# A change to a kernel

A Trainium2 kernel in raw Bass. Each change is traced through the code before it is run; then its result is given, and at the end why.

## The inputs

From the reference program:

~~~python
kernel_name = 'mk_vit_tower_d2_tok_img768_r4_dcd939'
~~~

The reference program's inputs, by name, type and shape:

~~~text
x: float32 [8, 3, 128, 128]
L0_tok_W: float32 [192, 768]
L0_tok_b: float32 [192]
L0_attn_w_inp: float32 [1, 192, 576]
L0_attn_b_inp: float32 [576]
L0_attn_w_out: float32 [1, 192, 192]
L0_attn_b_out: float32 [192]
L0_attn_omega: float32 [16, 16]
L0_ffn_Wg: float32 [192, 4]
L0_ffn_bg: float32 [4]
L0_ffn_Wge: float32 [4, 192, 8]
L0_ffn_bge: float32 [4, 8]
L0_ffn_W1: float32 [32, 192, 768]
L0_ffn_b1: float32 [32, 768]
L0_ffn_W2: float32 [32, 768, 192]
L0_ffn_b2: float32 [32, 192]
L1_attn_Wq: float32 [192, 192]
L1_attn_bq: float32 [192]
L1_attn_Wk: float32 [192, 192]
L1_attn_bk: float32 [192]
L1_attn_Wv: float32 [192, 192]
L1_attn_bv: float32 [192]
L1_attn_Wo: float32 [192, 192]
L1_attn_bo: float32 [192]
L1_ffn_gate_weight: float32 [8, 192]
L1_ffn_gate_bias: float32 [8]
L1_ffn_w1: float32 [8, 128, 192]
L1_ffn_w2: float32 [8, 192, 128]
L1_ffn_w3: float32 [8, 128, 192]
L1_ffn_sw1: float32 [128, 192]
L1_ffn_sw2: float32 [192, 128]
L1_ffn_sw3: float32 [128, 192]
~~~

## The kernel

This version passes the check below. Parts that the changes do not touch are left out, as marked.

~~~python
import math
from contextlib import ExitStack, nullcontext
import numpy as np
import concourse.bass as bass
from concourse import mybir
F32 = mybir.dt.float32
I32 = mybir.dt.int32
U32 = mybir.dt.uint32
F16 = mybir.dt.float16
BF16 = mybir.dt.bfloat16
ALU = mybir.AluOpType
ACT = mybir.ActivationFunctionType
X = mybir.AxisListType.X
P = 128
NIMG, NCH, IMG, PATCH = 8, 3, 128, 16
SIDE = IMG // PATCH
SEQ = SIDE * SIDE
TOK = NIMG * SEQ
NT = TOK // P
IPT = P // SEQ
D = 192
DA, DB = P, D - P
PD = NCH * PATCH * PATCH
KP = PD // P
H, HD = 12, 16
HPAD = 32
HG = P // HPAD
HB = H // HG
NPAIR = H // 2
VW = HD + 1
LN_EPS = 1e-5
RFM_EPS = 1e-6
G, EG = 4, 8
NE = G * EG
# ... lines 35 to 47 stand in the diff
N1 = E1 + 1
BIG = 1.0e30
BANK = 512
# ... lines 51 to 57 stand in the diff
NCONST = _at
def shape_constants():
    c = np.zeros((P, NCONST), np.float32)
    def put(name, a):
        c[:, CONST[name][0]:CONST[name][1]] = a
    row = np.arange(P)
    pos = row % SEQ
    put("ident", np.eye(P))
    put("causal", np.arange(SEQ)[None, :] >= pos[:, None])
    put("future", -BIG * (np.arange(SEQ)[None, :] > pos[:, None]))
    half = D // 2
    freq = (1.0 / (np.float32(10000.0) ** (np.arange(half, dtype=np.float32) * np.float32(2.0) / np.float32(D)))).astype(np.float32)
    ang = pos.astype(np.float32)[:, None] * freq[None, :]
    put("rope_cos", turn_pairs_apart(np.repeat(np.cos(ang), 2, axis=1)))
# ... lines 72 to 85 stand in the diff
def columns(w, twice=False, bias=None):
    out = np.zeros((P, 2, w.shape[1]), np.float32)
    out[:, 0], out[0:DB, 1] = w[0:DA], w[DA:D]
    if twice:
        out[DB:P, 1] = w[DA:D]
    if bias is not None:
# ... lines 92 to 99 left out
def laid_out(i):
# ... lines 101 to 115 left out
    b1T = np.zeros((P, KH, NE + OVPAD), np.float32)
# ... lines 117 to 121 left out
    w1 = i["L0_ffn_W1"]
    w1_tail = w1[:, DA:D].reshape(NE, DB, 2, HID // 2).transpose(0, 2, 1, 3).reshape(NE, P, HID // 2)
    w2 = i["L0_ffn_W2"].reshape(NE, KH, P, D).transpose(0, 2, 1, 3).reshape(NE, P, KH * D)
    a["experts"] = np.ascontiguousarray(np.concatenate([w1[:, 0:DA], w1_tail, w2], axis=2))
    w1, w3, w2 = (np.concatenate([i["L1_ffn_s" + n][None], i["L1_ffn_" + n]]) for n in ("w1", "w3", "w2"))
# ... lines 127 to 130 left out
def vit_tower(nc, dram, consts, out, dbg=None):
    es = ExitStack()
    with es:
        def sb(name, shape, dt=F32):
            return es.enter_context(nc.sbuf_tensor(name, shape, dt))
        def sem(name):
            return es.enter_context(nc.semaphore(name))
        xn_rows = nc.dram_tensor("xn_rows", (TOK, XW), F32).ap()
        y_picks = nc.dram_tensor("y_picks", (PICKS * TOK, D), F32).ap()
        cst = sb("cst", [P, NCONST])
# ... lines 141 to 147 stand in the diff
        wtokT = sb("wtokT", [P, KP, D])
        def views(tile, *shapes):
            out, at = [], 0
            for shape in shapes:
                n = math.prod(shape)
                v = tile[:, at:at + n]
                out.append(v.rearrange("p (a b) -> p a b", a=shape[0]) if len(shape) == 2 else v)
                at += n
# ... lines 156 to 162 stand in the diff
        wqkT0, wv0, wo0 = views(attn0_w, (3, D + 1), (2, D), (2, D))
        wqkv1, wo1, bo1 = views(attn1_in, (2, 3 * D), (2, D), (D,))
        wroute, broute, b1T, gate_wT, gate_b = views(route_in, (2, G + NE), (G + NE,), (KH, NE + OVPAD), (2, E1), (E1,))
        b1_rows, b2_rows = expert_rows[:, 0:HID], expert_rows[:, HID:HID + D]
        wo, bo = [wo0, wo1], [bo0, bo1]
# ... lines 168 to 183 left out
        probs = sb("probs", [P, NT, H, SEQ])
# ... lines 185 to 201 left out
        group_gate = sb("group_gate", [P, 2, NT, G])
        comb = sb("comb", [P, NT, NE])
        combT = sb("combT", [NE, TOK])
        extra = sb("extra", [P, 1 + NE])
        extra_sum = sb("extra_sum", [P, 1 + NE])
# ... lines 207 to 232 stand in the diff
        chosen_1 = [pick_e[:, r, 0, :].rearrange("p (t e) -> p t e", t=NT) for r in range(2)]
        score_sum, cw = sb("score_sum", [P, NT]), sb("cw", [P, NT, E1])
        rope_swap = after_probs.rearrange("p (t n) -> p t n", t=NT)
        silu = after_probs[:, 0:2 * TOK].rearrange("p (b n) -> p b n", b=2)
        gated = after_probs[:, 2 * TOK:4 * TOK].rearrange("p (b n) -> p b n", b=2)
        ps = es.enter_context(nc.psum_tensor("ps", [P, 8, BANK], F32))
        x_in_dma = [sem(f"x_in_dma{t}") for t in range(NT)]
        wtok_dma, const_dma, attn0_rows_dma, attn0_dma, attn1_dma = sem("wtok_dma"), sem("const_dma"), sem("attn0_rows_dma"), sem("attn0_dma"), sem("attn1_dma")
        pads_zeroed, rows_zeroed = sem("pads_zeroed"), sem("rows_zeroed")
        embed_mm = sem("embed_mm")
        filler_ready = sem("filler_ready")
        h_ready, hb_ready = sem("h_ready"), sem("hb_ready")
        moments, deviation = sem("moments"), sem("deviation")
        sqrt_loaded = sem("sqrt_loaded")
        xn_ready, xnT_mm, xnT_sb = sem("xn_ready"), sem("xnT_mm"), sem("xnT_sb")
        omega_step, omega_sb = sem("omega_step"), sem("omega_sb")
        w_feat_mm, w_feat_sb = sem("w_feat_mm"), sem("w_feat_sb")
        v_mm, v_sb = sem("v_mm"), sem("v_sb")
        qk_mm, feat_centred, qk_pad_ready = sem("qk_mm"), sem("feat_centred"), sem("qk_pad_ready")
        rope_sum = sem("rope_sum")
        qk_padT_mm, qk_padT_sb = sem("qk_padT_mm"), sem("qk_padT_sb")
        scores_mm, scores_read, centred, probs_exp = sem("scores_mm"), sem("scores_read"), sem("centred"), sem("probs_exp")
        probsT_mm, probsT_sb = sem("probsT_mm"), sem("probsT_sb")
        att_mm, att_ready, attT_mm, attT_sb, proj_mm = sem("att_mm"), sem("att_ready"), sem("attT_mm"), sem("attT_sb"), sem("proj_mm")
        route_dma, xn_dma = sem("route_dma"), sem("xn_dma")
        logits_mm, chosen_ready, counts_mm, count_col_mm = sem("logits_mm"), sem("chosen_ready"), sem("counts_mm"), sem("count_col_mm")
        tables_ready, onehot_ready, ids_mm, ids_sb = sem("tables_ready"), sem("onehot_ready"), sem("ids_mm"), sem("ids_sb")
        pool_may = sem("pool_may")
        gates_centred, gates_exp, comb_ready = sem("gates_centred"), sem("gates_exp"), sem("comb_ready")
        extra_col_ready, extra_at_mm, ov_onehot_ready, ov_mm, tile_info_ready = (
            sem("extra_col_ready"), sem("extra_at_mm"), sem("ov_onehot_ready"), sem("ov_mm"), sem("tile_info_ready"))
# ... lines 264 to 272 stand in the diff
        gate_mm, score_ready = sem("gate_mm"), sem("score_ready")
        up1_mm, silu_done, gated_ready, down1_mm, summed = sem("up1_mm"), sem("silu_done"), sem("gated_ready"), sem("down1_mm"), sem("summed")
# ... lines 275 to 298 stand in the diff
                    with engine.If(tiles > r * STEPS):
                        body(r + ROUNDS, r, False, tiles)
                    engine.nop()
            return tiles
        block = es.enter_context(nc.Block())
        @block.sync
        def _(sp):
            for t in range(NT):
                sp.dma_start(patchesT[:, t].rearrange("p k n -> p (k n)"), dram["patches"][:, t * KP * P:(t + 1) * KP * P]).then_inc(x_in_dma[t], 16)
            sp.dma_start(attn0_rows[:, :], dram["attn0_rows"]).then_inc(attn0_rows_dma, 16)
# ... lines 309 to 336 stand in the diff
        @block.gpsimd
        def _(pool):
            pool.memset(qk_pad[:, :, :, HD:HPAD], 0.0).then_inc(pads_zeroed, 1)
            pool.memset(v_bd[:, :, :, :], 0.0).then_inc(pads_zeroed, 1)
            pool.memset(att[:, :, D:XW], 0.0).then_inc(pads_zeroed, 1)
# ... lines 342 to 349 left out
            pool.tensor_copy(place16[:, :], const("place")).then_inc(tables_ready, 1)
            pool.tensor_copy(ident16[:, :], ident).then_inc(mask_ready, 1)
            pool.tensor_copy(future16[:, :, :], const("future").unsqueeze(1).to_broadcast([P, HB, SEQ])).then_inc(mask_ready, 1)
            pool.tensor_copy(row_codes[:, :, :, 0], const("token").unsqueeze(2).to_broadcast([P, NT, NE])).then_inc(tables_ready, 1)
            pool.wait_ge(attn0_rows_dma, 16)
            for a in range(2):
                if a == 1:
                    pool.wait_ge(attn1_dma, 16)
# ... lines 358 to 360 left out
                for t in range(NT):
                    pool.wait_ge(h_ready, h_round * NT + t + 1)
                    pool.tensor_tensor(hb[:, t], h[:, t], bo[a][:, :], ALU.add).then_inc(hb_ready, 1)
                if a == 0:
                    def gather(i, u, first=False):
                        tile, x_u = i * STEPS + u, u % RING
                        pool.wait_ge(ids_sb, tile + 1)
                        if not (first and u < RING):
                            pool.wait_ge(rowsT_mm, tile - RING + 1)
                        pool.sem_inc(pool_may, 1)
                        pool.indirect_dma_start(out=x_rows[:, x_u, :], out_offset=None, in_=xn_rows,
                                                in_offset=bass.IndirectOffsetOnAxis(ap=row_ids[:, u % STEPS, 0:1], axis=0),
                                                bounds_check=TOK - 1, oob_is_err=False).then_inc(x_dma[x_u], 16)
                    def send(i, ov_round, first, tiles):
                        for u in range(STEPS):
                            with where_tile(pool, tiles, ov_round, u):
                                with where_tile(pool, tiles, ov_round, u + IDS_AHEAD):
                                    gather(i, u + IDS_AHEAD)
                                pool.wait_ge(y_ready, i * STEPS + u + 1)
# ... lines 380 to 395 left out
        def _(act):
# ... lines 397 to 422 left out
            def features_turned(t):
                act.wait_ge(qk_padT_mm, t + 1)
                bank = TURN_BANK[0][t]
                act.activation(qk_padT[:, t].rearrange("p (b j) n -> p b (j n)", b=2), ps[:, bank:bank + 2, 0:HB * P], ACT.Identity,
                               bias=const("rfm_eps")).then_inc(qk_padT_sb, 1)
            def values_out(a, halves):
                act.wait_ge(v_mm, 2 * (a + 1))
                for g in halves:
                    for q in range(2):
                        rows = slice(q * SEQ, (q + 1) * SEQ)
# ... lines 433 to 445 left out
            def attention_1():
                for t in range(NT):
                    act.wait_ge(qk_mm, NT + t + 1)
                    act.copy(turned[:, t], ps[:, t, 0:2 * D]).then_inc(qk_sb, 1)
                for t in range(NT):
                    act.wait_ge(qk_padT_mm, NT + t + 1)
                    bank = TURN_BANK[1][t]
                    act.copy(qk_padT[:, t].rearrange("p (b j) n -> p b (j n)", b=2), ps[:, bank:bank + 2, 0:HB * P]).then_inc(qk_padT_sb, 1)
                def exponents(t):
                    act.wait_ge(centred, t + 1)
                    act.activation(probs[:, t].rearrange("p h k -> p (h k)"), probs[:, t].rearrange("p h k -> p (h k)"),
                                   ACT.Exp, scale=float(HD) ** -0.5).then_inc(probs_exp, 1)
                def probs_turned(t):
                    act.wait_ge(probsT_mm, t + 1)
                    bank = OUT_BANK[t]
                    act.copy(probsT[:, t].rearrange("p (b j) n -> p b (j n)", b=2), ps[:, bank:bank + 2, 0:HB * P]).then_inc(probsT_sb, 1)
# ... lines 462 to 475 left out
            act.activation(gates[:, 1, :], gates[:, 1, :], ACT.Exp).then_inc(gates_exp, 1)
            def gelus(i, ov_round, first, tiles):
                for u in range(STEPS):
                    tile = i * STEPS + u
# ... lines 480 to 495 stand in the diff
            turned_tokens(3)
            act.wait_ge(gate_mm, 1)
            act.activation(score[:, :, :].rearrange("p (t b) e -> p b t e", b=2), ps[:, 4:8:2, 0:NT // 2 * E1].rearrange("p b (t e) -> p b t e", e=E1),
                           ACT.Sigmoid).then_inc(score_ready, 1)
            def silus(n, u, first=False):
# ... lines 501 to 511 left out
        def _(pe):
            def keep_busy(n, bank, cols=2 * P):
                for _ in range(n):
                    nc.tensor.matmul(ps[:, bank, 0:cols], filler[:, 0:P], filler[:, 0:cols], start=True, stop=True)
# ... lines 516 to 549 left out
            def values_with_bias_row(wv):
                w = wv.rearrange("p c (j q d) -> p c q j d", q=2, d=HD)
                values_main(w)
                rows = slice(0, DB + 1)
# ... lines 554 to 584 left out
            def scores_by_key(t):
                for j in range(HB):
                    for b in range(IPT):
                        for i in range(HG):
                            rows, cols, half = slice(i * HPAD, (i + 1) * HPAD), slice(b * SEQ, (b + 1) * SEQ), slice(i % 2 * SEQ, (i % 2 + 1) * SEQ)
# ... lines 590 to 592 left out
            def attention_0():
                pe.wait_ge(w_feat_sb, 4)
                rows = slice(0, DB + 1)
# ... lines 596 to 629 left out
            def attention_1():
# ... lines 631 to 639 left out
                def scores(t):
# ... lines 641 to 643 left out
                    bank, at = t // 2 * HG, t % 2 * (BANK // 2)
                    for i in range(HG):
                        nc.tensor.matmul(ps[:, bank + i, at:at + HB * SEQ], ident16[:, :], future16[:, :, :].rearrange("p j k -> p (j k)"), start=True, stop=False, skip_group_check=True)
                    for i in range(HG):
                        for j in range(HB):
                            for b in range(IPT):
                                rows, cols = slice(i * HPAD, (i + 1) * HPAD), slice(b * SEQ, (b + 1) * SEQ)
# ... lines 651 to 697 left out
            for t in range(NT):
                rows = slice(t % 2 * DB, (t % 2 + 1) * DB)
# ... lines 700 to 704 left out
            nc.tensor.matmul(seen[:, 0:NT], const("before"), chosen[:, :, :], start=True, stop=False)
# ... lines 706 to 710 left out
            for t in range(NT):
                last = nc.tensor.matmul(ps[0:NE, 6, 0:1], chosen[:, t, :], const("ones", P, 1), start=(t == 0), stop=(t == NT - 1))
            last.then_inc(count_col_mm, 1)
            def ids_in(i, step, ov_round=None):
                tile, b = i * STEPS + step, step % 2
# ... lines 716 to 724 stand in the diff
                pe.wait_ge(x_dma[x_u], 16 * (i * (STEPS // RING) + u // RING + 1))
# ... lines 726 to 778 stand in the diff
            rows_in(0, 1)
# ... lines 780 to 788 stand in the diff
            pe.wait_ge(pick_diag_ready, NT)
            for t in range(NT):
                pe.wait_ge(y_back_dma[t], 16)
                for k in range(PICKS):
                    last = nc.tensor.matmul(ps[:, 2 * t, 0:D], pick_diag[:, k, t, :], y_back[:, t, k, :], start=False, stop=(k == PICKS - 1))
                last.then_inc(picks_mm, 1)
            turn_tokens(2)
            pe.wait_ge(attn1_dma, 16)
            for t in range(NT):
                rows, cols = slice(0, DB + 1), slice(t * P, (t + 1) * P)
                pe.wait_ge(xnT_sb, 2 * NT + (NT if t == 3 else t + 1))
                nc.tensor.matmul(ps[:, t, 0:2 * D], xnT[:, 0, cols], wqkv1[:, 0, 0:2 * D], start=True, stop=False)
                nc.tensor.matmul(ps[:, t, 0:2 * D], xnT[rows, 1, cols], wqkv1[rows, 1, 0:2 * D], start=False, stop=True).then_inc(qk_mm, 1)
# ... lines 802 to 804 left out
            pe.wait_ge(ffn_dma, 16)
# ... lines 806 to 810 left out
            for t in range(NT):
                rows = slice(t % 2 * DB, (t % 2 + 1) * DB)
                last = nc.tensor.matmul(gate_out(t), xnT[rows, 1, t * P:(t + 1) * P], gate_wT[rows, 1, :], start=False, stop=True, skip_group_check=True)
            last.then_inc(gate_mm, 1)
            def up1(n, u, first=False):
# ... lines 816 to 820 left out
                for m in range(2):
                    rows = slice(m * DB, (m + 1) * DB)
# ... lines 823 to 845 left out
        def _(dve):
            steps = [0]
            def step(ins):
                steps[0] += 1
                ins.then_inc(dve_step, 1)
                return steps[0]
            def after(n):
                dve.wait_ge(dve_step, n)
# ... lines 854 to 905 left out
            def values_out(a, halves):
                dve.wait_ge(v_mm, 2 * (a + 1))
                for g in halves:
                    for q in range(2):
                        rows = slice(q * SEQ, (q + 1) * SEQ)
# ... lines 911 to 927 left out
            def top2(jobs):
                def each(ins):
                    after([step(ins(*job)) for job in jobs][-1])
                for r in range(2):
                    src = (lambda v, rest: rest) if r else (lambda v, rest: v)
# ... lines 933 to 954 left out
            dve.tensor_tensor(chosen[:, :, :].rearrange(by_group, g=G), sel_e[:, :, :], by_expert(sel_g[:, :, :]), ALU.mult).then_inc(chosen_ready, 1)
            dve.tensor_tensor(gates[:, 1, :], best[:, 1, :], best[:, 0, :], ALU.subtract).then_inc(gates_centred, 1)
            dve.wait_ge(tables_ready, 2)
            codes = row_codes[:, :, :, 1].rearrange(by_group, g=G)
# ... lines 959 to 961 left out
            step(dve.memset(extra[:, 0:1], 0.0))
            dve.wait_ge(counts_mm, 1)
            count, place = ps[:, 7, NT * NE:(NT + 1) * NE], ps[:, 7, 0:NT * NE].rearrange("p (t e) -> p t e", t=NT)
            after(step(dve.scalar_tensor_tensor(out=home_place[:, :, :], in0=place, scalar=1.0, in1=chosen[:, :, :], op0=ALU.add, op1=ALU.mult)))
            after(codes_done)
            def mark(i, step_, ov_round=None):
# ... lines 968 to 980 stand in the diff
                dve.wait_ge(ids_mm, tile + 1)
                if not (first and step_ < STEPS):
                    dve.wait_ge(y_dma[step_ % RING], 16 * (i * (STEPS // RING) + step_ // RING - 1))
                dve.tensor_tensor(row_ids[:, step_ % STEPS, :], ps[:, step_ % 2, 2 * P:2 * P + 2], const("no_row"), ALU.add).then_inc(ids_sb, 1)
            def rows_out(u):
                dve.tensor_copy(x_rowsT[:, u % 2], ps[:, u % 2, 0:2 * P].rearrange("p (c n) -> p c n", c=2)).then_inc(rowsT_sb, 1)
            mark(0, 0)
            for u in range(1, IDS_AHEAD):
# ... lines 989 to 1010 stand in the diff
            step(dve.tensor_tensor(extra_end[:, :], extra_at[:, :], extra_col[:, :], ALU.add))
            after(step(dve.tensor_scalar(ov_from[:, :], const("index", NE), extra_at[:, 0:1], None, ALU.is_ge)))
# ... lines 1013 to 1019 stand in the diff
                dve.wait_ge(gates_exp, 1)
                after(step(dve.tensor_scalar(gate_sum[:, :], gates[:, 1, :], 1.0, None, ALU.add)))
                after(step(dve.reciprocal(gates[:, 0, :], gate_sum[:, :])))
                after(step(dve.tensor_tensor(gates[:, 1, :], gates[:, 1, :], gates[:, 0, :], ALU.mult)))
# ... lines 1024 to 1030 left out
            def pick_diagonals(k):
                after(weighted[0])
                dve.tensor_tensor(pick_diag[:, k], ident.unsqueeze(1).to_broadcast([P, NT, P]),
                                  pick_w[:, k * NT:(k + 1) * NT].unsqueeze(2).to_broadcast([P, NT, P]), ALU.mult).then_inc(pick_diag_ready, 1)
            def combine_weights():
# ... lines 1036 to 1041 left out
                step(dve.tensor_tensor(group_gate[:, 0], group_gate[:, 0], group_gate[:, 1], ALU.add))
                after(step(dve.tensor_tensor(work[0], work[0], work[1], ALU.add)))
                dve.tensor_tensor(comb[:, :, :].rearrange(by_group, g=G), work[0], by_expert(group_gate[:, 0]), ALU.mult).then_inc(comb_ready, 1)
            def results(i, ov_round, first, tiles):
                for u in range(STEPS):
# ... lines 1047 to 1057 stand in the diff
                            pick_diagonals(u - 3)
                        dve.wait_ge(down_mm, i * STEPS + u + 1)
# ... lines 1060 to 1065 stand in the diff
                dve.tensor_tensor(h[:, t], ps[:, 2 * t, 0:D], h[:, t], ALU.add).then_inc(h_ready, 1)
                token_moments(2, t)
            layer_norm(2)
            def rotate(t):
                x2 = turned[:, t].rearrange("p (a h r e) -> p a h r e", a=2, r=2, e=HD // 2)
# ... lines 1071 to 1077 left out
                dve.tensor_tensor(qk_pad[:, t, :, 0:HD], fexp[:, t], rope_swap[:, t, 0:2 * D].rearrange("p (h f) -> p h f", f=HD), ALU.add).then_inc(qk_pad_ready, 1)
            def centre(t):
                dve.wait_ge(scores_mm, NT + t // 2 * 2 + 2)
                bank, at = t // 2 * HG, t % 2 * (BANK // 2)
                src = ps[:, bank:bank + HG, at:at + HB * SEQ].rearrange("p i (j k) -> p i j k", j=HB)
                top = rowmax[:, t].rearrange("p (i j) -> p i j", i=HG)
                after(step(dve.tensor_reduce(top, src, X, ALU.max)))
                dve.tensor_tensor(probs[:, t].rearrange("p (j i) k -> p i j k", i=HG), src, top.unsqueeze(3).to_broadcast([P, HG, HB, SEQ]), ALU.subtract).then_inc(centred, 1)
# ... lines 1086 to 1118 left out
            def add_expert(n, u):
                dve.wait_ge(down1_mm, n + 1)
                dve.wait_ge(summed, n)
                for t in range(NT):
                    ins = dve.scalar_tensor_tensor(out=h[:, t], in0=ps[:, 6 - 2 * u + t // 2, (t % 2) * D:(t % 2 + 1) * D],
# ... lines 1124 to 1129 left out
            for g in range(2):
                hg = h[:, 2 * g:2 * g + 2, :]
                ins = dve.tensor_tensor(hg, ps[:, 6 + g, 0:2 * D].rearrange("p (t d) -> p t d", t=2), hg, ALU.add)
# ... lines 1133 to 1141 left out
TILE_INFO = 2
COMB_STEPS = (4, 5)
# ... lines 1144 to 1149 left out
def kernel(**inputs):
# ... lines 1151 to 1154 left out
    dram = {name[3:]: nc.dram_tensor(name, a.shape, F32, kind="ExternalInput").ap() for name, a in arrays.items()}
# ... lines 1156 to 1160 left out
~~~

## The check

Each version is built for the chip and then run in the instruction-level simulator with its race detector on. The run must end, and the outputs must be finite and agree with the reference within bounds. A version can fail by a data race, a semaphore race, a deadlock, NaN or inf, wrong values, a read of memory that it has not written, or a refusal by the build. The simulator fills memory that was never written with NaN and refuses most reads of bytes that still belong to an earlier tile.

## Change 1, to the kernel above

~~~diff
--- before.py
+++ after.py
@@ -35,13 +35,20 @@
 HID = 768
 KH = HID // P
 PICKS = 4
-NOV = (TOK * PICKS) // P - 1
+SLOTS = 64
+PAIR = P // SLOTS
 XW = D + DB
 RING = 4
 STEPS = 8
-ROUNDS = NE // STEPS
-OV_ROUNDS = -(-NOV // STEPS)
-OVPAD = (OV_ROUNDS + 1) * STEPS
+PASSES = NE // PAIR
+ROUNDS = PASSES // STEPS
+MORE = TOK // SLOTS - 1
+OV_PASSES = (TOK * PICKS) // P
+NOV = OV_PASSES * PAIR
+OV_ROUNDS = OV_PASSES // STEPS
+OVPAD = (OV_ROUNDS + 1) * STEPS * PAIR
+W1_COLS = HID + HID // 2
+W_COLS = W1_COLS + KH * D
 IDS_AHEAD = 4
 HOT_AHEAD = 5
 E1, INTER = 8, 128
@@ -51,7 +58,7 @@
 CONST = {}
 _at = 0
 for _name, _w in (("ident", P), ("causal", SEQ), ("future", SEQ), ("rope_cos", D), ("rope_sin", D),
-                  ("before", P), ("earlier", EG), ("place", P),
+                  ("before", P), ("earlier", EG), ("place", SLOTS),
                   ("ones", P), ("index", NOV), ("row", 1), ("token", NT), ("y_row", NT), ("no_row", 2), ("ov_first", OVPAD), ("ln_eps", 1), ("rfm_eps", 1)):
     CONST[_name] = (_at, _at + _w)
     _at += _w
@@ -72,14 +79,14 @@
     put("rope_sin", turn_pairs_apart(np.stack([-np.sin(ang), np.sin(ang)], axis=2).reshape(P, D)))
     put("before", row[:, None] < row[None, :])
     put("earlier", EG - np.arange(EG)[None, :])
-    put("place", 1 + np.arange(P)[None, :])
+    put("place", 1 + np.arange(SLOTS)[None, :])
     put("ones", 1.0)
     put("index", np.arange(NOV)[None, :])
     put("row", row[:, None])
     put("token", row[:, None] + P * np.arange(NT)[None, :] - TOK)
     put("y_row", PICKS * (row[:, None] + P * np.arange(NT)[None, :] - TOK))
     put("no_row", np.array([TOK, PICKS * TOK])[None, :])
-    put("ov_first", P * np.arange(OVPAD)[None, :])
+    put("ov_first", SLOTS * np.arange(OVPAD)[None, :])
     put("ln_eps", LN_EPS)
     put("rfm_eps", np.where(row % HPAD < HD, RFM_EPS, 0.0)[:, None])
     return c
@@ -141,7 +148,8 @@
         def const(name, rows=P, cols=None):
             a, b = CONST[name]
             return cst[0:rows, a:(b if cols is None else a + cols)]
-        ffn1 = sb("ffn1", [P, N1 * (3 * P + D)])
+        late_in = sb("late_in", [P, 9 * D + N1 * (3 * P + D)])
+        attn1_in, ffn1 = late_in[:, 0:9 * D], late_in[:, 9 * D:]
         w13T = ffn1[:, 0:2 * N1 * P].rearrange("p (e m d) -> p e m d", e=N1, m=2)
         w13T_tail = ffn1[:, 2 * N1 * P:3 * N1 * P].rearrange("p (e c) -> p e c", e=N1)
         w2T = ffn1[:, 3 * N1 * P:].rearrange("p (e d) -> p e d", e=N1)
@@ -156,7 +164,6 @@
             return out
         attn0_rows = sb("attn0_rows", [P, 2 * D + P])
         attn0_w = sb("attn0_w", [P, 3 * (D + 1) + 4 * D])
-        attn1_in = sb("attn1_in", [P, 9 * D])
         route_in = sb("route_in", [P, 3 * (G + NE) + KH * (NE + OVPAD) + 3 * E1])
         expert_rows = sb("expert_rows", [NE, HID + D])
         btok, omega_raw, bo0 = views(attn0_rows, (D,), (P,), (D,))
@@ -207,26 +214,31 @@
         home_place = sb("home_place", [P, NT, NE], F16)
         ov_shift = sb("ov_shift", [P, NE])
         ov_place = sb("ov_place", [P, NT, NE])
-        place16 = sb("place16", [P, P], F16)
+        place16 = sb("place16", [P, SLOTS], F16)
         ident16, future16 = sb("ident16", [P, P], BF16), sb("future16", [P, HB, SEQ], BF16)
         onehot = sb("onehot", [P, 2, NT, P], F16)
         row_codes = sb("row_codes", [P, NT, NE, 2], F16)
+        ov_codes = sb("ov_codes", [P, 2, PAIR, NT, 2], F16)
         row_ids = sb("row_ids", [P, STEPS, 2], U32)
         extra_col, extra_at, extra_end = sb("extra_col", [NE, 1]), sb("extra_at", [NE, 1]), sb("extra_end", [NE, 1])
         ov_from, ov_onehot = sb("ov_from", [NE, NOV]), sb("ov_onehot", [NE, NOV])
-        tile_expert, ov_tiles = sb("tile_expert", [1, OVPAD], I32), sb("ov_tiles", [1, 1], I32)
+        tile_expert, ov_passes = sb("tile_expert", [1, OVPAD], I32), sb("ov_passes", [1, 1], I32)
+        more_tiles, more_passes, pass_count = sb("more_tiles", [P, NE, MORE]), sb("more_passes", [1, OV_PASSES]), sb("pass_count", [1, 1])
         pick_g, pick_e = sb("pick_g", [P, 2, NT, G]), sb("pick_e", [P, 2, NT, NE])
         pick_gates = sb("pick_gates", [P, PICKS, NT, G])
         pick_w = sb("pick_w", [P, PICKS * NT])
-        expert_w = sb("expert_w", [P, RING, HID + HID // 2 + KH * D])
-        w1, w1_tail = expert_w[:, :, 0:HID], expert_w[:, :, HID:HID + HID // 2]
-        w2 = expert_w[:, :, HID + HID // 2:].rearrange("p u (c d) -> p u c d", c=KH)
+        expert_w = sb("expert_w", [P, 4 * W_COLS])
+        after_probs = probs[:, :, :, :].rearrange("p t h k -> p (t h k)")
+        weights = [expert_w[:, n * W_COLS:(n + 1) * W_COLS] for n in range(4)] + [late_in[:, n * W_COLS:(n + 1) * W_COLS] for n in range(3)] + [after_probs[:, 0:W_COLS]]
+        w1 = [w[:, 0:HID] for w in weights]
+        w1_tail = [w[:, HID:W1_COLS] for w in weights]
+        w2 = [w[:, W1_COLS:].rearrange("p (c d) -> p c d", c=KH) for w in weights]
+        raw = after_probs[:, W_COLS:W_COLS + HID]
         x_rows = sb("x_rows", [P, RING, XW])
         after_exp = fexp[:, :, :, :].rearrange("p t h f -> p (t h f)")
         x_rowsT = after_exp[:, 0:4 * P].rearrange("p (b c n) -> p b c n", b=2, c=2)
         y_rows = after_exp[:, 4 * P:4 * P + RING * D].rearrange("p (u n) -> p u n", u=RING)
         hidden = turned[:, :, :].rearrange("p t n -> p (t n)").rearrange("p (b c n) -> p b c n", b=2, c=KH)
-        after_probs = probs[:, :, :, :].rearrange("p t h k -> p (t h k)")
         y_back = qk_padT[:, :, :, :].rearrange("p t j n -> p t (j n)").rearrange("p t (k d) -> p t k d", k=PICKS)
         score, biased = sb("score", [P, NT, E1]), sb("biased", [P, NT, E1])
         group_sum, shut = sb("group_sum", [P, NT, G]), sb("shut", [P, NT, G])
@@ -264,9 +276,9 @@
         b1T_sb = sem("b1T_sb")
         combT_sb = sem("combT_sb")
         pick_diag_ready, picks_mm = sem("pick_diag_ready"), sem("picks_mm")
-        w_dma, x_dma, y_dma = ([sem(f"{n}{u}") for u in range(RING)] for n in ("w_dma", "x_dma", "y_dma"))
-        rowsT_mm, rowsT_sb, up_mm, gelu_done, down_mm, y_ready = (
-            sem("rowsT_mm"), sem("rowsT_sb"), sem("up_mm"), sem("gelu_done"), sem("down_mm"), sem("y_ready"))
+        w1_dma, w2_dma, x_dma, y_dma = ([sem(f"{n}{u}") for u in range(RING)] for n in ("w1_dma", "w2_dma", "x_dma", "y_dma"))
+        rowsT_mm, rowsT_sb, up_mm, raw_sb, rawT_mm, gelu_done, down_mm, y_ready = (
+            sem("rowsT_mm"), sem("rowsT_sb"), sem("up_mm"), sem("raw_sb"), sem("rawT_mm"), sem("gelu_done"), sem("down_mm"), sem("y_ready"))
         y_back_dma = [sem(f"y_back_dma{t}") for t in range(NT)]
         ffn_dma = sem("ffn_dma")
         qk_sb, rope_cos_part, mask_ready = sem("qk_sb"), sem("rope_cos_part"), sem("mask_ready")
@@ -275,24 +287,24 @@
         dve_step = sem("dve_step")
         out_dma = sem("out_dma")
         ident = const("ident")
-        def number_of_ov_tiles(engine):
+        def number_of_ov_passes(engine):
             engine.wait_ge(tile_info_ready, TILE_INFO)
-            return engine.value_load(ov_tiles[0:1, 0:1], min_val=0, max_val=NOV)
+            return engine.value_load(ov_passes[0:1, 0:1], min_val=0, max_val=OV_PASSES)
         def where_tile(engine, tiles, ov_round, step):
             if ov_round is None or (isinstance(ov_round, int) and ov_round * STEPS + step < 0):
                 return nullcontext()
             return engine.If(tiles > ov_round * STEPS + step)
         def is_overflow(ov_round, step):
             return ov_round is not None and not (isinstance(ov_round, int) and ov_round * STEPS + step < 0)
-        def expert_of(engine, i, ov_round, step):
+        def expert_of(engine, i, ov_round, step, q):
             if not is_overflow(ov_round, step):
-                return i * STEPS + step
-            return engine.value_load(tile_expert[0:1, bass.ds(ov_round * STEPS + step, 1)], min_val=0, max_val=NE - 1)
+                return i * (STEPS * PAIR) + step * PAIR + q
+            return engine.value_load(tile_expert[0:1, bass.ds(ov_round * (STEPS * PAIR) + step * PAIR + q, 1)], min_val=0, max_val=NE - 1)
+        def slots_of(q):
+            return slice(q * SLOTS, (q + 1) * SLOTS)
         def rounds(engine, body):
             body(0, None, True, None)
-            with engine.Fori(1, ROUNDS - 1) as i:
-                body(i, None, False, None)
-            tiles = number_of_ov_tiles(engine)
+            tiles = number_of_ov_passes(engine)
             body(ROUNDS - 1, -1, False, tiles)
             with engine.If(tiles > 0):
                 with engine.Fori(0, OV_ROUNDS) as r:
@@ -309,28 +321,44 @@
             sp.dma_start(attn0_w[:, :], dram["attn0_w"]).then_inc(attn0_dma, 16)
             sp.dma_start(route_in[:, :], dram["route_in"]).then_inc(route_dma, 16)
             sp.dma_start(expert_rows[:, :], dram["expert_rows"]).then_inc(route_dma, 16)
-            def load_expert(e, u, done):
-                sp.dma_start(expert_w[:, u, :], dram["experts"][bass.ds(e, 1), :, :].rearrange("a p n -> (a p) n")).then_inc(done, 16)
-            for u in range(RING):
-                load_expert(u, u, w_dma[u])
+            def load_pair(i, ov_round, u, cols, done):
+                for q in range(PAIR):
+                    e = expert_of(sp, i, ov_round, u, q)
+                    sp.dma_start(weights[u % RING * PAIR + q][:, cols], dram["experts"][bass.ds(e, 1), :, cols].rearrange("a p n -> (a p) n")).then_inc(done[u % RING], 16)
+            def load_first(i, ov_round, u):
+                load_pair(i, ov_round, u, slice(0, W1_COLS), w1_dma)
+            def load_second(i, ov_round, u):
+                load_pair(i, ov_round, u, slice(W1_COLS, W_COLS), w2_dma)
+            for u in range(RING // 2):
+                load_first(0, None, u)
+                load_second(0, None, u)
             sp.wait_ge(xn_ready, 2 * NT)
             rows = xn_rows.rearrange("(t p) d -> p t d", p=P)
             sp.dma_start(rows[:, :, 0:D], xn[:, :, 0:D]).then_inc(xn_dma, 16)
             sp.dma_start(rows[:, :, D:XW], xn[:, :, DA:D]).then_inc(xn_dma, 16)
-            sp.dma_start(attn1_in[:, :], dram["attn1_in"]).then_inc(attn1_dma, 16)
-            sp.dma_start(ffn1[:, :], dram["ffn1_in"]).then_inc(ffn_dma, 16)
+            for u in range(RING // 2, RING):
+                load_first(0, None, u)
+                load_second(0, None, u)
+            sp.wait_ge(up_mm, 1)
+            load_first(0, None, RING)
             def feed(i, ov_round, first, tiles):
                 for u in range(STEPS):
                     with where_tile(sp, tiles, ov_round, u):
+                        with where_tile(sp, tiles, ov_round, u + 1 + RING):
+                            sp.wait_ge(up_mm, i * STEPS + u + 2)
+                            load_first(i, ov_round, u + 1 + RING)
                         with where_tile(sp, tiles, ov_round, u + RING):
                             sp.wait_ge(down_mm, i * STEPS + u + 1)
-                            load_expert(expert_of(sp, i, ov_round, u + RING), u % RING, w_dma[u % RING])
+                            load_second(i, ov_round, u + RING)
             tiles = rounds(sp, feed)
+            sp.wait_ge(down_mm, tiles + PASSES)
+            sp.dma_start(attn1_in, dram["attn1_in"]).then_inc(attn1_dma, 16)
             for u in range(RING):
-                sp.wait_ge(y_dma[u], 16 * ((tiles + (NE + RING - 1 - u)) // RING))
+                sp.wait_ge(y_dma[u], 16 * ((tiles + (PASSES + RING - 1 - u)) // RING))
             y_tok = y_picks.rearrange("(t p k) d -> t p (k d)", p=P, k=PICKS)
             for t in range(NT):
                 sp.dma_start(y_back[:, t].rearrange("p k d -> p (k d)"), y_tok[t]).then_inc(y_back_dma[t], 16)
+            sp.dma_start(ffn1, dram["ffn1_in"]).then_inc(ffn_dma, 16)
             sp.wait_ge(summed, N1)
             sp.dma_start(out.rearrange("(t i) s d -> (i s) t d", t=NT), h[:, :, :]).then_inc(out_dma, 16)
             sp.wait_ge(out_dma, 16)
@@ -480,16 +508,18 @@
                     if first and u == 1:
                         act.wait_ge(ov_mm, 1)
                         act.copy(b1T[:, :, NE:NE + NOV], ps[:, 7, 256:256 + KH * NOV].rearrange("p (c e) -> p c e", c=KH)).then_inc(b1T_sb, 1)
-                        act.copy(tile_expert[0:1, 0:NOV], ps[0:1, 7, 384:384 + NOV]).then_inc(tile_info_ready, 1)
+                        act.copy(tile_expert[0:1, 0:NOV], ps[0:1, 7, 256 + KH * NOV:256 + (KH + 1) * NOV]).then_inc(tile_info_ready, 1)
                     with where_tile(act, tiles, ov_round, u):
-                        act.wait_ge(up_mm, tile + 1)
-                        if first and u in COMB_STEPS:
-                            at = 2 * P * COMB_STEPS.index(u)
-                            act.copy(combT[:, at:at + 2 * P].rearrange("e (b n) -> e b n", b=2), ps[0:NE, 2 + 2 * (u % 2):4 + 2 * (u % 2), 3 * P:4 * P]).then_inc(combT_sb, 1)
-                        for c in range(KH):
-                            last = act.activation(hidden[:, u % 2, c, :], ps[:, 2 + 2 * (u % 2) + c // 3, (c % 3) * P:(c % 3 + 1) * P], ACT.Gelu,
-                                                  bias=b1T[:, c, bass.ds(tile, 1)])
-                        last.then_inc(gelu_done, 1)
+                        for half in range(2):
+                            act.wait_ge(rawT_mm, 2 * tile + half + 1)
+                            if first and u in COMB_STEPS:
+                                at = P * (2 * COMB_STEPS.index(u) + half)
+                                act.copy(combT[:, at:at + P], ps[0:NE, 4 + half, 3 * P:4 * P]).then_inc(combT_sb, 1)
+                            for c in range(KH // 2):
+                                for q in range(PAIR):
+                                    last = act.activation(hidden[:, u % 2, half * (KH // 2) + c, slots_of(q)], ps[:, 4 + half, c * P + q * SLOTS:c * P + (q + 1) * SLOTS],
+                                                          ACT.Gelu, bias=b1T[:, half * (KH // 2) + c, bass.ds(tile * PAIR + q, 1)])
+                            last.then_inc(gelu_done, 1)
             rounds(act, gelus)
             turned_tokens(2)
             attention_1()
@@ -716,9 +746,12 @@
                 pe.wait_ge(onehot_ready, tile + 1)
                 if not (isinstance(tile, int) and tile < 2):
                     pe.wait_ge(ids_sb, tile - 1)
-                one = bass.ds(expert_of(pe, i, ov_round, step), 1)
+                if not (isinstance(tile, int) and tile < IDS_AHEAD):
+                    pe.wait_ge(rowsT_sb, tile - 1)
                 for t in range(NT):
-                    last = nc.tensor.matmul(ps[:, b, 2 * P:2 * P + 2], onehot[:, b, t, :], row_codes[:, t, one, :], start=(t == 0), stop=(t == NT - 1))
+                    for q in range(PAIR):
+                        codes = ov_codes[:, b, q, t] if is_overflow(ov_round, step) else row_codes[:, t, expert_of(pe, i, ov_round, step, q)]
+                        last = nc.tensor.matmul(ps[slots_of(q), b, 2 * P:2 * P + 2], onehot[:, b, t, slots_of(q)], codes, start=(t == 0), stop=(t == NT - 1))
                 last.then_inc(ids_mm, 1)
             def rows_in(i, u):
                 b, x_u = u % 2, u % RING
@@ -726,53 +759,65 @@
                 for c in range(2):
                     last = nc.tensor.transpose(ps[:, b, c * P:(c + 1) * P], x_rows[:, x_u, c * P:(c + 1) * P], ident)
                 last.then_inc(rowsT_mm, 1)
-            def up_in(i, u, first=False):
-                buf, w_u = u % 2, u % RING
-                pe.wait_ge(w_dma[w_u], 16 * (i * (STEPS // RING) + u // RING + 1))
+            def up_in(i, u):
+                buf, w_u = u % 2, u % RING * PAIR
+                pe.wait_ge(w1_dma[u % RING], 16 * PAIR * (i * (STEPS // RING) + u // RING + 1))
                 pe.wait_ge(rowsT_sb, i * STEPS + u + 1)
                 for half in range(2):
-                    for c in range(KH // 2):
-                        nc.tensor.matmul(ps[:, 2 + 2 * buf + half, c * P:(c + 1) * P], w1[:, w_u, (c + 3 * half) * P:(c + 3 * half + 1) * P],
-                                         x_rowsT[:, buf, 0, :], start=(c == 0), stop=False, skip_group_check=True)
+                    for q in range(PAIR):
+                        nc.tensor.matmul(ps[slots_of(q), 2 + half, 0:HID // 2], x_rowsT[:, buf, 0, slots_of(q)],
+                                         w1[w_u + q][:, half * (HID // 2):(half + 1) * (HID // 2)], start=True, stop=False, skip_group_check=True)
+                for q in range(PAIR):
+                    for half in range(2):
+                        rows = slice(half * DB, (half + 1) * DB)
+                        last = nc.tensor.matmul(ps[slots_of(q), 2 + half, 0:HID // 2], x_rowsT[rows, buf, 1, slots_of(q)],
+                                                w1_tail[w_u + q][rows, :], start=False, stop=True, skip_group_check=True)
+                last.then_inc(up_mm, 1)
+            def turn_raw(i, u, first=False):
+                pe.wait_ge(raw_sb, i * STEPS + u + 1)
                 if first and u in COMB_STEPS:
                     pe.wait_ge(comb_ready, 1)
-                    for half in range(2):
-                        nc.tensor.matmul(ps[0:NE, 2 + 2 * buf + half, 3 * P:4 * P], comb[:, 2 * COMB_STEPS.index(u) + half, :], ident,
-                                         start=False, stop=True, skip_group_check=True)
-                for c in range(KH // 2):
-                    for half in range(2):
-                        rows = slice(half * DB, (half + 1) * DB)
-                        last = nc.tensor.matmul(ps[:, 2 + 2 * buf + half, c * P:(c + 1) * P], w1_tail[rows, w_u, c * P:(c + 1) * P],
-                                                x_rowsT[rows, buf, 1, :], start=False, stop=True, skip_group_check=True)
-                last.then_inc(up_mm, 1)
+                for half in range(2):
+                    if first and u in COMB_STEPS:
+                        nc.tensor.transpose(ps[0:NE, 4 + half, 3 * P:4 * P], comb[:, 2 * COMB_STEPS.index(u) + half, :], ident)
+                    for c in range(KH // 2):
+                        at = (half * (KH // 2) + c) * P
+                        last = nc.tensor.transpose(ps[:, 4 + half, c * P:(c + 1) * P], raw[:, at:at + P], ident)
+                    last.then_inc(rawT_mm, 1)
             def experts(i, ov_round, first, tiles):
                 for u in range(STEPS):
                     with where_tile(pe, tiles, ov_round, u):
                         with where_tile(pe, tiles, ov_round, u + 1):
-                            up_in(i, u + 1, first)
+                            up_in(i, u + 1)
                         with where_tile(pe, tiles, ov_round, u + IDS_AHEAD):
                             ids_in(i, u + IDS_AHEAD, ov_round)
-                        with where_tile(pe, tiles, ov_round, u + 2):
-                            rows_in(i, u + 2)
+                        if first and u == 1:
+                            pe.wait_ge(tile_info_ready, TILE_INFO)
+                            pe.wait_ge(b1T_sb, 1)
+                        if not (first and u < 2):
+                            pe.wait_ge(y_ready, i * STEPS + u - 1)
+                        pe.wait_ge(w2_dma[u % RING], 16 * PAIR * (i * (STEPS // RING) + u // RING + 1))
+                        for c in range(KH):
+                            if c % (KH // 2) == 0:
+                                pe.wait_ge(gelu_done, i * (2 * STEPS) + 2 * u + c // (KH // 2) + 1)
+                            for q in range(PAIR):
+                                last = nc.tensor.matmul(ps[slots_of(q), 6 + u % 2, 0:D], hidden[:, u % 2, c, slots_of(q)], w2[u % RING * PAIR + q][:, c, :],
+                                                        start=(c == 0), stop=(c == KH - 1))
+                        last.then_inc(down_mm, 1)
                         if first and u == 0:
                             pe.wait_ge(ov_onehot_ready, 1)
                             for c in range(KH):
                                 nc.tensor.matmul(ps[:, 7, 256 + c * NOV:256 + (c + 1) * NOV], b1_rows[:, c * P:(c + 1) * P], ov_onehot[:, :], start=True, stop=True)
-                            nc.tensor.matmul(ps[0:1, 7, 384:384 + NOV], const("row", NE), ov_onehot[:, :], start=True, stop=True).then_inc(ov_mm, 1)
-                        if first and u == 1:
-                            pe.wait_ge(tile_info_ready, TILE_INFO)
-                            pe.wait_ge(b1T_sb, 1)
-                        pe.wait_ge(gelu_done, i * STEPS + u + 1)
-                        if not (first and u < 2):
-                            pe.wait_ge(y_ready, i * STEPS + u - 1)
-                        for c in range(KH):
-                            last = nc.tensor.matmul(ps[:, 6 + u % 2, 0:D], hidden[:, u % 2, c, :], w2[:, u % RING, c, :], start=(c == 0), stop=(c == KH - 1))
-                        last.then_inc(down_mm, 1)
+                            nc.tensor.matmul(ps[0:1, 7, 256 + KH * NOV:256 + (KH + 1) * NOV], const("row", NE), ov_onehot[:, :], start=True, stop=True).then_inc(ov_mm, 1)
+                        with where_tile(pe, tiles, ov_round, u + 1):
+                            turn_raw(i, u + 1, first)
+                        with where_tile(pe, tiles, ov_round, u + 3):
+                            rows_in(i, u + 3)
             pe.wait_ge(tables_ready, 2)
             for u in range(IDS_AHEAD):
                 ids_in(0, u)
                 keep_busy(1, 5, P)
-            keep_busy(5, 5)
+            keep_busy(1, 5)
             pe.wait_ge(ids_sb, 3)
             rows_in(0, 0)
             pe.wait_ge(ids_sb, 4)
@@ -780,9 +825,11 @@
             up_in(0, 0)
             pe.wait_ge(extra_col_ready, 1)
             nc.tensor.matmul(ps[0:NE, 6, 1:2], const("before", NE, NE), extra_col[:, :], start=True, stop=True).then_inc(extra_at_mm, 1)
+            turn_raw(0, 0)
+            rows_in(0, 2)
             tiles = rounds(pe, experts)
-            pe.wait_ge(y_ready, tiles + NE)
-            pe.wait_ge(combT_sb, 2)
+            pe.wait_ge(y_ready, tiles + PASSES)
+            pe.wait_ge(combT_sb, 4)
             for t in range(NT):
                 nc.tensor.matmul(ps[:, 2 * t, 0:D], combT[:, t * P:(t + 1) * P], b2_rows[:, :], start=True, stop=False)
             keep_busy(1, 7)
@@ -968,13 +1015,18 @@
                 tile, b = i * STEPS + step_, step_ % 2
                 if not (isinstance(tile, int) and tile < 2):
                     dve.wait_ge(ids_mm, tile - 1)
-                where = place16[:, :].unsqueeze(1).to_broadcast([P, NT, P])
-                one = bass.ds(expert_of(dve, i, ov_round, step_), 1)
                 if is_overflow(ov_round, step_):
-                    ins = dve.scalar_tensor_tensor(out=onehot[:, b], in0=ov_place[:, :, one].to_broadcast([P, NT, P]),
-                                                   scalar=const("ov_first")[:, bass.ds(ov_round * STEPS + step_, 1)], in1=where, op0=ALU.subtract, op1=ALU.is_equal)
+                    where = place16[:, :].unsqueeze(1).to_broadcast([P, NT, SLOTS])
+                    for q in range(PAIR):
+                        one = bass.ds(expert_of(dve, i, ov_round, step_, q), 1)
+                        dve.tensor_copy(ov_codes[:, b, q].unsqueeze(2), row_codes[:, :, one, :])
+                        ins = dve.scalar_tensor_tensor(out=onehot[:, b, :, slots_of(q)], in0=ov_place[:, :, one].to_broadcast([P, NT, SLOTS]),
+                                                       scalar=const("ov_first")[:, bass.ds(ov_round * (STEPS * PAIR) + step_ * PAIR + q, 1)], in1=where,
+                                                       op0=ALU.subtract, op1=ALU.is_equal)
                 else:
-                    ins = dve.tensor_tensor(onehot[:, b], home_place[:, :, one].to_broadcast([P, NT, P]), where, ALU.is_equal)
+                    two = bass.ds(expert_of(dve, i, ov_round, step_, 0), PAIR)
+                    ins = dve.tensor_tensor(onehot[:, b].rearrange("p t (q n) -> p t q n", q=PAIR), home_place[:, :, two].unsqueeze(3).to_broadcast([P, NT, PAIR, SLOTS]),
+                                            place16[:, :].unsqueeze(1).unsqueeze(1).to_broadcast([P, NT, PAIR, SLOTS]), ALU.is_equal)
                 ins.then_inc(onehot_ready, 1)
             def ids_out(i, step_, first=False):
                 tile = i * STEPS + step_
@@ -989,22 +1041,27 @@
                 mark(0, u)
                 ids_out(0, u - 1, True)
             ids_out(0, IDS_AHEAD - 1, True)
-            def extra_tiles(dst, src):
-                after(step(dve.tensor_scalar(dst, src, float(P), None, ALU.is_gt)))
-                for m in range(2, NT):
-                    ins = dve.scalar_tensor_tensor(out=dst, in0=src, scalar=float(m * P), in1=dst, op0=ALU.is_gt, op1=ALU.add)
-                    if m < NT - 1:
-                        after(step(ins))
-                return ins
+            def raw_out(i, u):
+                dve.wait_ge(up_mm, i * STEPS + u + 1)
+                dve.tensor_copy(raw.rearrange("p (h n) -> p h n", h=2), ps[:, 2:4, 0:HID // 2]).then_inc(raw_sb, 1)
+            thresholds = const("ov_first")[:, 1:1 + MORE]
             dve.wait_ge(count_col_mm, 1)
-            extra_tiles(extra_col[:, :], ps[0:NE, 6, 0:1]).then_inc(extra_col_ready, 1)
+            after(step(dve.tensor_tensor(more_tiles[0:NE, 0, :], ps[0:NE, 6, 0:1].to_broadcast([NE, MORE]), thresholds[0:NE], ALU.is_gt)))
+            dve.tensor_reduce(extra_col[:, :], more_tiles[0:NE, 0, :], X, ALU.add).then_inc(extra_col_ready, 1)
+            dve.wait_ge(extra_col_ready, 1)
             dve.wait_ge(rowsT_mm, 1)
             rows_out(0)
-            after(step(extra_tiles(extra[:, 1:1 + NE], count)))
+            after(step(dve.tensor_tensor(more_tiles[:, :, :], count.unsqueeze(2).to_broadcast([P, NE, MORE]), thresholds.unsqueeze(1).to_broadcast([P, NE, MORE]), ALU.is_gt)))
+            after(step(dve.tensor_reduce(extra[:, 1:1 + NE], more_tiles[:, :, :], X, ALU.add)))
             after(step(dve.tensor_tensor_scan(extra_sum[:, :], const("ones", P, 1 + NE), extra[:, :], 0.0, ALU.mult, ALU.add)))
             dve.wait_ge(rowsT_mm, 2)
             rows_out(1)
-            dve.tensor_copy(ov_tiles[0:1, 0:1], extra_sum[0:1, NE:NE + 1]).then_inc(tile_info_ready, 1)
+            after(step(dve.tensor_scalar(more_passes[:, :], const("index", 1).rearrange("p (n q) -> p n q", q=PAIR)[:, :, 0], extra_sum[0:1, NE:NE + 1], None, ALU.is_lt)))
+            after(step(dve.tensor_reduce(pass_count[:, :], more_passes[:, :], X, ALU.add)))
+            dve.tensor_copy(ov_passes[0:1, 0:1], pass_count[:, :]).then_inc(tile_info_ready, 1)
+            raw_out(0, 0)
+            dve.wait_ge(rowsT_mm, 3)
+            rows_out(2)
             mark(0, HOT_AHEAD - 1)
             dve.wait_ge(extra_at_mm, 1)
             after(step(dve.tensor_copy(extra_at[:, :], ps[0:NE, 6, 1:2])))
@@ -1013,7 +1070,7 @@
             dve.scalar_tensor_tensor(out=ov_onehot[:, :], in0=const("index", NE), scalar=extra_end[:, 0:1], in1=ov_from[:, :],
                                      op0=ALU.is_lt, op1=ALU.mult).then_inc(ov_onehot_ready, 1)
             def ov_places():
-                after(step(dve.tensor_scalar(ov_shift[:, :], extra_sum[:, 0:NE], float(P), float(P), ALU.mult, ALU.subtract)))
+                after(step(dve.tensor_scalar(ov_shift[:, :], extra_sum[:, 0:NE], float(SLOTS), float(SLOTS), ALU.mult, ALU.subtract)))
                 after(step(dve.tensor_tensor(ov_place[:, :, :], home_place[:, :, :], ov_shift[:, :].unsqueeze(1).to_broadcast([P, NT, NE]), ALU.add)))
                 after(step(dve.tensor_tensor(ov_place[:, :, :], ov_place[:, :, :], chosen[:, :, :], ALU.mult)))
             def pick_weights():
@@ -1047,11 +1104,10 @@
                     with where_tile(dve, tiles, ov_round, u):
                         with where_tile(dve, tiles, ov_round, u + HOT_AHEAD):
                             mark(i, u + HOT_AHEAD, ov_round)
-                        with where_tile(dve, tiles, ov_round, u + 2):
-                            dve.wait_ge(rowsT_mm, i * STEPS + u + 3)
-                            with where_tile(dve, tiles, ov_round, u + IDS_AHEAD):
-                                ids_out(i, u + IDS_AHEAD, first)
-                            rows_out(u)
+                        with where_tile(dve, tiles, ov_round, u + 1):
+                            raw_out(i, u + 1)
+                        with where_tile(dve, tiles, ov_round, u + IDS_AHEAD):
+                            ids_out(i, u + IDS_AHEAD, first)
                         if first and u < 3:
                             (pick_weights, combine_weights, ov_places)[u]()
                         if first and 3 <= u < 3 + PICKS:
@@ -1060,6 +1116,9 @@
                         if not (first and u < RING):
                             dve.wait_ge(y_dma[u % RING], 16 * (i * (STEPS // RING) + u // RING))
                         dve.tensor_copy(y_rows[:, u % RING, :], ps[:, 6 + u % 2, 0:D]).then_inc(y_ready, 1)
+                        with where_tile(dve, tiles, ov_round, u + 3):
+                            dve.wait_ge(rowsT_mm, i * STEPS + u + 4)
+                            rows_out(u + 3)
             rounds(dve, results)
             for t in range(NT):
                 dve.wait_ge(picks_mm, t + 1)
~~~

### Trace

1. The diff, hunk by hunk.
   - Constants: SLOTS=64, PAIR=2, PASSES=16, ROUNDS=2, MORE=7, OV_PASSES=16, NOV=32, OV_ROUNDS=2, OVPAD=48, W1_COLS=1152, W_COLS=2304.
   - Tables: `place` narrows to 64 columns, and `ov_first` steps by 64.
   - SBUF: `late_in` joins `attn1_in` and `ffn1`. There are eight weight buffers over `expert_w`, `late_in` and `after_probs`; `raw`, `ov_codes`, `more_tiles` and `more_passes` are new.
   - Semaphores: `w1_dma`, `w2_dma`, `raw_sb` and `rawT_mm` are new; `gelu_done` now rises twice per pass.
   - `rounds`: the Fori over home rounds goes.
   - SP: pair loads, with `attn1_in` and `ffn1` loaded late.
   - ACT: Gelu in halves from banks 4 and 5.
   - PE: ids per pair, up into banks 2 and 3, `turn_raw` into banks 4 and 5; the overflow block moves behind the down matmuls.
   - DVE: pair marks, `raw_out`, new counting, `rows_out` three ahead.

2. Sizes. `late_in` is 1728 + 9*576 = 6912 = 3*2304 columns, so weights 4 to 6 fill it exactly. `after_probs` is 4*12*64 = 3072 = 2304 + 768, so weight 7 and `raw` fit without overlap. Bank 7 ends at column 256 + 7*32 = 480, below 512. Growth in SBUF is roughly 1.5 KiB, mostly `more_tiles` and `route_in`, and the large buffers keep their sums.

3. Overflow counting. A count of 512 exceeds 64..448, giving 7 extra tiles, which MORE covers. `more_passes` compares 0, 2, ..., 30 with the total, so it sums to ceil(total/2), at most 16. Home experts run to 1*16 + 7*2 + 1 = 31, and the first overflow step uses `tile_expert` at -16+16+q = q. These indices agree.

4. Weight loads. Can a later load satisfy an earlier wait on `w1_dma[0]`? Step 0 waits for 32, the sum of both DMAs. Step 4's loads are issued only after `sp.wait_ge(up_mm, 1)`, past that wait. For step 5, SP waits `up_mm` 2, and buffer 1 is free. For the second part, SP waits `down_mm` u+1 before reloading. At overflow step 8 the load sits under `tiles > 0`, and the PE consumes it under the same condition. No count is ambiguous.

5. Do the late inputs destroy live weights? `attn1_in` starts after `down_mm` reaches tiles+16, when every weight read is over. Pool's wait on `attn1_dma` is in a=1, behind its a=0 sends, while SP waits on those sends' `y_dma` only after starting the `attn1_in` DMA. There is no cycle. `probs` is loaded over after `xn_ready` 8; attention 0's own use of it, if any, lies in left-out lines.

6. `raw` is single. DVE's `raw_out(u+1)` waits `up_mm` u+2, which follows `turn_raw(u)` on the PE; the Trainium skill's TensorE page says matmuls start and complete in program order, so those reads have ended. In banks 2 and 3, `up_in(u+1)` follows `turn_raw(u)`, which waited `raw_sb` u+1. That closes both directions.

7. Banks 4 and 5. For pass 0 ACT reads bank 4 after `rawT_mm` 1 and bank 5 after 2. The PE's down(0) waits `gelu_done` 1 and 2 before `turn_raw(0,1)`. Halfway, pass 7 waits 15 and 16; the last home pass, i=1 u=7, waits 16+14+1 = 31 and 32. The combT copies precede the Gelu that increments. The banks are guarded.

8. Banks 0 and 1. `ids_in` tile 4 waits `ids_sb` 3 and `rowsT_sb` 3, covering the bank 0 reads of tile 2. `rows_in(0,3)` into bank 1 follows `up_in(0,1)`, which waited `rowsT_sb` 2. `rows_out(3)` overwrites `x_rowsT` buffer 1 after `raw_out(0,1)` waited `up_mm` 2. Nothing is loose here.

9. Row tiles. Tail half 0 always writes bank 2 and half 1 bank 3, so the concurrent 64-row tiles never share a bank.

10. Now the moved block. Formerly `pe.wait_ge(ov_onehot_ready, 1)` at u=0 preceded the down matmuls. Now down(0) comes first, writing `ps[slots_of(q), 6 + u % 2, 0:D]`: bank 6, partitions 0..63 then 64..127, columns 0..191. Who still reads bank 6? DVE does: `dve.wait_ge(extra_at_mm, 1)` then `dve.tensor_copy(extra_at[:, :], ps[0:NE, 6, 1:2])`, partitions 0..31, column 1. Is that read ordered before down(0)?

11. The PE's waits after the `extra_at` matmul and up to down(0), in order: `raw_sb` 1; `x_dma[2]`; `w1_dma[1]` 32 and `rowsT_sb` 2 in `up_in(0,1)`; `onehot_ready` 5, `ids_sb` 3 and `rowsT_sb` 3 in `ids_in(0,4)`; `w2_dma[0]` 32; `gelu_done` 1. The `y_ready` wait is skipped for u<2.

12. DVE's order is `raw_out(0,0)` (raw_sb 1), `rows_out(2)` (rowsT_sb 3), `mark(0, HOT_AHEAD - 1)` (onehot_ready 5), then the wait on `extra_at_mm` and the bank 6 read. Every DVE increment the PE waits on comes before the read. `gelu_done` comes from ACT, whose tile 0 body waits only `rawT_mm` 1 and 2; its `ov_mm` wait is for u == 1. `w2_dma[0]` was loaded at the start. No chain carries the read's completion.

13. After the read come the extra_end steps and `ov_onehot_ready`, which the PE now awaits only after `last.then_inc(down_mm, 1)`. So down(0) may overwrite column 1 while or before DVE reads it, in the same bank and quadrant. The PSUM page says the hardware does not arbitrate such an access. Short timing may favour DVE, but a favourable schedule is not an order.

14. Bank 7 after the move: the overflow matmuls wait `ov_onehot_ready`, behind DVE's read of `count`; down(1) waits `tile_info_ready` 2 and `b1T_sb` 1, behind ACT's copies. ACT reaches `ov_mm` after pass 0's Gelu, which down(0) needs, so no cycle arises.

15. Forecast: arithmetic, loads and the other banks look sound and no deadlock shows. The fault met first should be the unordered pair on bank 6, DVE's `extra_at` read against the first down matmul, reported as a data race.

Verdict before the run: it fails with a data race (chance of passing: 14 in 100).

### Result

The version failed with a data race.

~~~text
PsumBankConflict: PSUM bank conflict (core 0): PE WRITE(ps) and the earlier DVE READ(ps) both use PSUM bank 6, partitions 0-31, and nothing orders them: the earlier instruction is DVE instruction #132 and engine PE is only synchronized with DVE instructions through #131.
Prior Instruction I-6254 : DVE TensorCopy wait:S[extra_at_mm]>=1 out=[dt.float32@extra_at_set:[[1, 32], [1, 1]]] in=[dt.float32@ps_set+3073:[[4096, 32], [1, 1]]]  update:S[dve_step]++1
Current Instruction I-3787 :  PE Matmult wait:S[gelu_done]>=1 out=[dt.float32@ps_set+3072:[[4096, 64], [1, 192]]] in=[dt.float32@expert_w_set+1152:[[9216, 128], [1, 192]], dt.float32@turned_set:[[1536, 128], [1, 64]]] start_tensor_calc=True stop_tensor_calc=False tile_size=(128, 64) tile_position=(0, 0) 
~~~

## Trying a fix

Steps 10 to 13 found this: DVE #132 is the `extra_at` copy (`ps_set+3073`, bank 6, column 1), and the matmul at `ps_set+3072` is down(0). PE is synchronized only through #131, because `ov_onehot_ready` is awaited too late. That wait must precede down(0).

~~~diff
--- before.py
+++ after.py
@@ -797,4 +797,6 @@
                         if not (first and u < 2):
                             pe.wait_ge(y_ready, i * STEPS + u - 1)
+                        if first and u == 0:
+                            pe.wait_ge(ov_onehot_ready, 1)
                         pe.wait_ge(w2_dma[u % RING], 16 * PAIR * (i * (STEPS // RING) + u // RING + 1))
                         for c in range(KH):
@@ -806,5 +808,4 @@
                         last.then_inc(down_mm, 1)
                         if first and u == 0:
-                            pe.wait_ge(ov_onehot_ready, 1)
                             for c in range(KH):
                                 nc.tensor.matmul(ps[:, 7, 256 + c * NOV:256 + (c + 1) * NOV], b1_rows[:, c * P:(c + 1) * P], ov_onehot[:, :], start=True, stop=True)
~~~

`ov_onehot_ready` rises after the bank 6 read has been awaited through `after`, so down(0) is ordered behind #132, and the overflow matmuls still follow the same wait. DVE reaches that increment needing only `up_mm` 1, `rowsT_mm` 3, `ids_mm` 3 and `extra_at_mm` 1, all issued by the PE earlier, so no cycle forms. No count or space changes. The remaining risk is a second fault in the large change that this conflict hid, perhaps in left-out lines. Chance of passing: 72 in 100.

The patched version passed the check.

The run confirms that the wait before down(0) ends the bank 6 conflict and that no second fault shows in the simulator; the patched version was not run on a chip. The patch cures the fault and gives up only the overlap of down(0) with DVE's `ov_onehot` work. The forecast's "needing only" is false: `ids_out(0, IDS_AHEAD - 1, True)` first waits for `ids_mm` 4, and `count_col_mm` 1 is awaited too.

## Why change 1 failed

Two engines that touch one PSUM bank and quadrant need an order between them; the PSUM page of the Trainium skill gives the rule. Before the change `pe.wait_ge(ov_onehot_ready, 1)` stood ahead of the first down matmul and supplied that order.

On a chip, by that page, nothing arbitrates: an overlap raises `PSUM_COLLISION` and can corrupt the read. Whether the two overlap on silicon was not run.

The trace in hindsight. Steps 10 to 13 decided the case, and they hold. The recount holds as well: 6912 = 3*2304 and 3072 = 2304 + 768 columns, bank 7 up to 480, `gelu_done` 15 and 16 for pass 7, 31 and 32 for the last home pass. The patched version differs from the failing one only in the place of one wait, so the weight buffers, `raw`, the id banks and the counting of steps 2 to 9 pass the check as they stand. Step 5 left attention 0's use of `probs`, if any, to unprinted lines; the patched version's pass settles it for the simulator only.

To carry over. When a block is moved behind other matmuls together with its semaphore wait, list which PSUM accesses of another engine that wait also ordered, and check that each matmul now issued first that writes the same bank and quadrant is still ordered against them by some other wait.
